# A change to a kernel

A Trainium2 kernel in raw Bass. Each change is traced through the code before it is run; then its result is given, and at the end why.

## The inputs

From the reference program:

~~~python
kernel_name = 'mk_rec_standalone_d1_rec_r8_d3ff70'
_drawn_inputs = setup_inputs
def setup_inputs(seed: int=0):
    np.random.seed(seed)
    _w = jnp.asarray
    def _rec_inputs():
        import jax
        import jax.numpy as jnp
        _rk = jax.random.key(seed)
        r_sae_features = jax.random.uniform(jax.random.fold_in(_rk, 1), (1024, 2048), jnp.float32, 0.0, 1)
        return r_sae_features
    r_sae_features = _rec_inputs()
    def _L0_rec_setup():
        import jax, jax.numpy as jnp
        import numpy as np
        B, N, D, O = (1024, 2048, 512, 512)
        key = jax.random.key(seed)
        ks = jax.random.split(key, 8)
        s = lambda k, shape, scale: jax.random.normal(k, shape, dtype=jnp.float32) * scale
        return {'sae_features': jax.random.uniform(ks[0], (B, N), dtype=jnp.float32), 'emb': s(ks[1], (N, D), 0.02), 'linear_w': s(ks[2], (O, N), 0.01), 'linear_b': s(ks[3], (O,), 0.01), 'mlp1_w': s(ks[4], (D, D), 0.04), 'mlp1_b': s(ks[5], (D,), 0.01), 'mlp2_w': s(ks[6], (O, D), 0.04), 'mlp2_b': s(ks[7], (O,), 0.01)}
    _L0_rec_all = _L0_rec_setup()
    _L0_rec_in = {k: v for k, v in _L0_rec_all.items() if k in ('emb', 'linear_w', 'linear_b', 'mlp1_w', 'mlp1_b', 'mlp2_w', 'mlp2_b')}
    del _L0_rec_all
    return {'r_sae_features': r_sae_features, 'L0_rec_emb': _L0_rec_in['emb'], 'L0_rec_linear_w': _L0_rec_in['linear_w'], 'L0_rec_linear_b': _L0_rec_in['linear_b'], 'L0_rec_mlp1_w': _L0_rec_in['mlp1_w'], 'L0_rec_mlp1_b': _L0_rec_in['mlp1_b'], 'L0_rec_mlp2_w': _L0_rec_in['mlp2_w'], 'L0_rec_mlp2_b': _L0_rec_in['mlp2_b']}
def setup_inputs(seed=0):
    import zlib
    import numpy as np
    out = dict(_drawn_inputs(seed))
    spreads = {}
    factors = {}
    for name, (base, spread) in spreads.items():
        noise = np.random.default_rng([zlib.crc32(name.encode()), seed]).standard_normal(out[name].shape)
        drawn = base * np.exp(spread * noise) if base else spread * noise
        out[name] = jnp.asarray(drawn.astype(out[name].dtype))
    for name, factor in factors.items():
        out[name] = (out[name] * factor).astype(out[name].dtype)
    return out
~~~

## The kernel

This version passes the check below. Parts that the changes do not touch are left out, as marked.

~~~python
from contextlib import ExitStack
import concourse.bass as bass
from concourse import mybir
F32 = mybir.dt.float32
F32R = mybir.dt.float32r
ALU = mybir.AluOpType
ACT = mybir.ActivationFunctionType
P = 128
PB, PA, PC, PE_, PD, PF, PG = range(7)
STEPS = 4
SL_STEPS = 7 * STEPS
A12, A21, A11, A22 = range(4)
# ... lines 13 to 15 left out
BANK_SET = {PA: 0, PB: 1, PC: 1, PE_: 0, PD: 1, PF: 0, PG: 0}
FRESH = (PA, PB, PC)
C_AT = {PB: 0, PA: 0, PD: 2, PE_: 2, PC: 6, PF: 6, PG: 4}
RING = 3
QA, QB, QE, QC, QF, QD, QG = range(7)
Q_STEPS = 7 * STEPS
Q_RING = 4
Q_FRESH = (QA, QB, QC)
MA, MC, ME, MB, MF, MD, MG = range(7)
M_BANK = {MA: 0, MC: 2, ME: 0, MB: 6, MF: 0, MD: 2, MG: 0}
# ... lines 26 to 32 stand in the diff
def build(nc, xT, emb, linT, w1T, w2T, bias, outT):
    KT, _, B = xT.shape
    D = emb.shape[2]
    DT = D // P
    NB = 512
    H = B // NB
# ... lines 39 to 45 stand in the diff
        def sem(name):
            return ctx.enter_context(nc.semaphore(name))
        RING_AT, X_AT, SIG_AT, WRAW_AT, TAU_AT, S_AT, LIN_AT = 0, 48, 112, 128, 152, 168, 184
        R12_AT, R21_AT, R11_AT = X_AT, X_AT + 16, X_AT + 32
        base = (nc.sbuf_base + 31) // 32 * 32
        ctx.enter_context(nc.sbuf_tensor("arena", [P, 200 * 256], F32))
        b_sb = ctx.enter_context(nc.sbuf_tensor("b_sb", [P, 3, DT], F32))
# ... lines 53 to 76 left out
        w2_raw = at("w2_raw", [P, DT, D], R11_AT + 8)
        w1_hi = at("w1_hi", [P, DT, D], SIG_AT, F32R)
        w1_lo = at("w1_lo", [P, DT, D], SIG_AT + 8, F32R)
        w2_hi = at("w2_hi", [P, DT, D], R21_AT + 8, F32R)
        w2_lo = at("w2_lo", [P, DT, D], RING_AT + 32, F32R)
        q_part = at("q_part", [P, 4, NB], R11_AT + 8)
        n_sum = [at("n_sum0", [P, 4, NB], R21_AT), at("n_sum1", [P, 4, NB], RING_AT + 24)]
# ... lines 84 to 86 left out
        m_at = {MA: WRAW_AT, MC: R12_AT, ME: R12_AT + 8, MB: TAU_AT, MF: RING_AT, MD: RING_AT + 8, MG: RING_AT + 16}
# ... lines 88 to 93 left out
        v_hi = at("v_hi", [P, 8, NH], RING_AT + 40, F32R)
        v_lo = at("v_lo", [P, 8, NH], WRAW_AT + 8, F32R)
        l_at = {LA: WRAW_AT, LG: TAU_AT, LC: RING_AT, LE: RING_AT + 8, LB: R12_AT + 8, LF: R12_AT, LD: RING_AT + 16}
        l_hi = [at(f"l_hi{i}", [P, 2, NB], l_at[i], F32R) for i in range(7)]
        l_lo = [at(f"l_lo{i}", [P, 2, NB], l_at[i] + 4, F32R) for i in range(7)]
        y_part = [at(f"y_part{k}", [P, 2, NB], SIG_AT + 4 * k) for k in range(3)]
        psum = ctx.enter_context(nc.psum_tensor("psum", [P, BANKS, NB], F32))
# ... lines 101 to 134 left out
        qx_lo_ready = sem("qx_lo_ready")
        qw_hi_ready = sem("qw_hi_ready")
        qw_lo_ready = sem("qw_lo_ready")
        q_step_done = sem("q_step_done")
# ... lines 139 to 143 left out
        qf_summed = sem("qf_summed")
# ... lines 145 to 158 left out
        u_ready = sem("u_ready")
        n_ready = sem("n_ready")
        t_ready = sem("t_ready")
        t_hi_ready = sem("t_hi_ready")
        t_lo_ready = sem("t_lo_ready")
        m_hi_ready = sem("m_hi_ready")
        m_lo_ready = sem("m_lo_ready")
        m_bank_summed = sem("m_bank_summed")
        m_done = sem("m_done")
        z_begun = sem("z_begun")
        z_done = sem("z_done")
# ... lines 170 to 175 stand in the diff
        v_lo_ready = sem("v_lo_ready")
        n2_ready = sem("n2_ready")
        l_hi_ready = sem("l_hi_ready")
        l_lo_ready = sem("l_lo_ready")
        l_bank_summed = sem("l_bank_summed")
        l_part_summed = sem("l_part_summed")
        l_done = sem("l_done")
        y_copied = sem("y_copied")
        y_added = [sem(f"y_added{k}") for k in range(3)]
        y_begun = sem("y_begun")
        y_ready = sem("y_ready")
        w1_hi_ready = sem("w1_hi_ready")
        w1_lo_ready = sem("w1_lo_ready")
        w2_hi_ready = sem("w2_hi_ready")
        w2_lo_ready = sem("w2_lo_ready")
# ... lines 191 to 214 left out
        def q_source(m):
            i, j = divmod(m, STEPS)
            return sig_part(j) if i == QC else x_part({QA: A11, QB: A12, QE: A11, QF: A21, QD: A12, QG: A22}[i], j)
        def f_source(p):
            i, h = divmod(p, 2)
            return {QA: f11, QB: f21, QE: f11, QC: t1, QF: f12, QD: f22, QG: f21}[i][:, 4 * h:4 * h + 4, :]
        def m_source(i):
            if i in (MA, MB, MG):
                j = {MA: 6, MB: 4, MG: 0}[i]
                return s[:, j:j + 2, :]
            k = 2 * {MC: 0, ME: 1, MF: 2, MD: 3}[i]
            return n_sum[k // 4][:, k % 4:k % 4 + 2, :]
# ... lines 227 to 234 left out
        def _(sp):
# ... lines 236 to 240 left out
            def load_w(n):
                if n >= RING and (n - RING) // STEPS in (PC, PE_):
                    sp.wait_ge(w_combined, w_combinings(n - RING))
                elif n >= RING + 2:
                    sp.wait_ge(w_lo_ready, n - RING)
                elif n == RING + 1:
                    sp.wait_ge(w1_halves_lo, 2)
                elif n == RING:
# ... lines 249 to 272 left out
            for t in range(2):
                sp.dma_start(x[:, A12 * 8 + 2 + t, :], xT[10 + t, :, 0:NB]).then_inc(x1_loaded[t], 16)
                for src, c0 in ((emb, 0), (linT, NH)):
                    sp.dma_start(w_raw[0][:, 2 + t, c0:c0 + NH], src[10 + t, :, 0:NH]).then_inc(w1_landed[t], 16)
            for n in range(2, SL_STEPS):
# ... lines 278 to 283 left out
                if n == 3:
                    sp.dma_start(b_sb[:], bias).then_inc(b_loaded, 16)
# ... lines 286 to 304 left out
            sp.wait_ge(qx_lo_ready, (QE + 1) * STEPS)
# ... lines 306 to 308 left out
            sp.wait_ge(qf_summed, 16)
            sp.dma_start(w2_raw[:], w2T.rearrange("t p n -> p t n")).then_inc(w2_loaded, 16)
            for n, (j, c0, c1) in enumerate(RESULTS):
                h, o = divmod(j, DT)
                sp.wait_ge(y_ready, n + 1)
                sp.dma_start(outT[o, :, h * NB + c0:h * NB + c1], lin[:, j, c0:c1]).then_inc(stored, 16)
            sp.wait_ge(stored, 16 * len(RESULTS))
        @block.gpsimd
        def _(gp):
            def sum_z1(j):
                gp.wait_ge(z1_begun, j + 1)
                gp.wait_ge(r_squared[A22], j + 1)
                gp.dma_start(sig_part(j), x_part(A22, j), accum_op=ALU.add).then_inc(z1_summed[j], 16)
            def sum_z3(j):
                gp.wait_ge(r_squared[A21], j + 1)
                gp.wait_ge(r_squared[A11], j + 1)
                gp.dma_start(x_part(A21, j), x_part(A11, j), accum_op=ALU.add).then_inc(z3_summed[j], 16)
            def sum_z2(j):
                gp.wait_ge(z1_summed[j], 16)
                gp.wait_ge(z3_summed[j], 16)
                gp.wait_ge(qx_lo_ready, j + 1)
                gp.dma_start(x_part(A11, j), sig_part(j), accum_op=ALU.add).then_inc(z2_summed[j], 16)
            def sum_z4(j):
                gp.wait_ge(z2_summed[j], 16)
                gp.wait_ge(qx_lo_ready, STEPS + j + 1)
                gp.dma_start(x_part(A12, j), x_part(A11, j), accum_op=ALU.add).then_inc(z4_summed[j], 16)
            def sum_t4(h):
                gp.wait_ge(t2_ready, h + 1)
                gp.wait_ge(qw_lo_ready, 2 * QB + h + 1)
                gp.dma_start(f_half(f21, h), f_half(f11, h), accum_op=ALU.add).then_inc(t4_summed[h], 16)
# ... lines 339 to 355 left out
            gp.wait_ge(q_copied, 2)
            gp.wait_ge(s_squared, 2)
            gp.dma_start(s[:, 2:4, :], q_part[:, 0:2, :], accum_op=ALU.add).then_inc(qe_summed, 16)
            gp.wait_ge(q_copied, 4)
            gp.wait_ge(s_squared, 3)
            gp.dma_start(s[:, 6:8, :], q_part[:, 2:4, :], accum_op=ALU.add).then_inc(qc_summed, 16)
            gp.wait_ge(q_copied, 6)
            gp.wait_ge(qc_summed, 16)
            gp.dma_start(s[:, 6:8, :], q_part[:, 0:2, :], accum_op=ALU.add).then_inc(qf_summed, 16)
            v11, v22 = w2_raw[:, 2:4, 0:NH], w2_raw[:, 0:2, NH:]
            gp.wait_ge(v_begun, 1)
# ... lines 367 to 379 stand in the diff
            def product(bank, sta, st, d, mov, mt, start=False, stop=False, skip=False):
                return nc.tensor.matmul(psum[:, bank, :], sta[:, st, d * P:(d + 1) * P], mov[:, mt, :],
                                        start=start, stop=stop, skip_group_check=skip)
            def three(bank, s_hi, s_lo, st, d, m_hi, m_lo, mt, start=False, stop=False, skip=False):
                product(bank, s_hi, st, d, m_hi, mt, start, skip=skip)
                product(bank, s_hi, st, d, m_lo, mt, skip=skip)
                return product(bank, s_lo, st, d, m_hi, mt, False, stop, skip=skip)
            pe.wait_ge(zeros_ready, 1)
            for _ in range(WARM_UPS):
                nc.tensor.matmul(psum[:, BANKS - 1, :], zeros[:, 0:P], zeros[:], start=True, stop=True)
            SET = BANK_SET[PB] * DT
            pe.wait_ge(x0_loaded[0], 16)
            pe.wait_ge(e0_loaded, 16)
            for d in range(2):
                mm = product(SET + d, w_raw[0], 0, d, x, A12 * 8, start=True)
            mm.then_inc(e0_used, 1)
            for n, (t, half) in enumerate(((0, 1), (1, 0), (1, 1))):
                pe.wait_ge(x0_hi_ready, t + 1)
                pe.wait_ge(w0_hi_ready, n + 1)
                for d in (2 * half, 2 * half + 1):
                    product(SET + d, sta_hi[0], t, d, mov_hi[0], t, start=t == 0)
                if t == 0:
                    pe.wait_ge(x0_lo_ready, 1)
                    for d in (2 * half, 2 * half + 1):
                        product(SET + d, sta_hi[0], t, d, mov_lo[0], t)
                pe.wait_ge(w0_lo_ready, n + 1)
                for d in (2 * half, 2 * half + 1):
                    product(SET + d, sta_lo[0], t, d, mov_hi[0], t)
                if t == 1:
                    pe.wait_ge(x0_lo_ready, 2)
                    for d in (2 * half, 2 * half + 1):
                        mm = product(SET + d, sta_hi[0], t, d, mov_lo[0], t)
            mm.then_inc(step_done, 1)
            for t in range(2):
# ... lines 414 to 421 left out
                for d in range(DT):
                    mm = product(SET + d, sta_hi[1], t, d, mov_lo[1], t)
            mm.then_inc(step_done, 1)
            for n in range(2, SL_STEPS):
# ... lines 426 to 430 left out
                for d in range(DT):
# ... lines 432 to 438 left out
                    for t in range(2):
                        mm = three(BANK_SET[i] * DT + d, sta_hi[r], sta_lo[r], t, d, mov_hi[r], mov_lo[r], t,
# ... lines 441 to 443 left out
                    if d == DT - 1:
                        mm.then_inc(step_done, 1)
                    elif j == STEPS - 1:
                        mm.then_inc(bank_summed, 1)
            for m in range(Q_STEPS):
# ... lines 449 to 453 left out
                pe.wait_ge(qx_lo_ready, m + 1)
                for d in range(2):
                    if j == 0 and i < 2:
                        pe.wait_ge(dve_evicted, dves(PD) - DT + 2 * i + d + 1)
                    elif j == 0:
                        if i == QE:
                            pe.wait_ge(q_read, d + 1)
                        elif i in (QF, QD):
                            pe.wait_ge(q_copied, {QF: 0, QD: 2}[i] + d + 1)
                        elif i == QC:
                            pe.wait_ge(u_ready, d + 1)
                        else:
                            pe.wait_ge(q_copied, 4 + d + 1)
                    for t in range(2):
                        mm = three(DT + i % 2 * 2 + d, qs_hi[p % 2], qs_lo[p % 2], m % 2 * 2 + t, d,
# ... lines 469 to 471 left out
                    if d == 1:
                        mm.then_inc(q_step_done, 1)
                    elif j == STEPS - 1:
                        mm.then_inc(q_bank_summed, 1)
            pe.wait_ge(w1_hi_ready, 1)
            pe.wait_ge(w1_lo_ready, 1)
            for i in range(7):
                pe.wait_ge(m_hi_ready, 7 if i == MG else M_SPLIT.index(i) + 1)
                pe.wait_ge(m_lo_ready, 7 if i == MG else M_SPLIT.index(i) + 1)
                if i in (MC, MF):
                    pe.wait_ge(t_hi_ready, 1 if i == MC else 2)
                    pe.wait_ge(t_lo_ready, 1 if i == MC else 2)
                if i == MB:
                    pe.wait_ge(u_ready, 4)
                for d in range(2):
                    if i in (ME, MF, MD):
                        pe.wait_ge(z_begun, {ME: 0, MD: 2, MF: 4}[i] + d + 1)
                    if i == MG:
                        pe.wait_ge(z_done, 2 + d + 1)
                    for t in range(2):
                        if i in (MA, MB, MD):
                            wt, wd = (2 if i == MA else 0) + t, d + (2 if i == MD else 0)
                            w_hi, w_lo = w1_hi, w1_lo
                        else:
                            wt, wd = 2 * {MC: 0, ME: 1, MF: 2, MG: 3}[i] + t, d
                            w_hi, w_lo = t_hi, t_lo
# ... lines 498 to 527 stand in the diff
                if i == LA:
                    pe.wait_ge(z_done, 2)
                if i == LG:
                    pe.wait_ge(u_ready, 6)
                if i == LC:
                    pe.wait_ge(z_done, 6)
                if i == LB:
# ... lines 535 to 548 stand in the diff
                            wt, wd = (2 if i == LA else 0) + t, d + (2 if i == LD else 0)
                            w_hi, w_lo = w2_hi, w2_lo
                        else:
                            wt, wd = 2 * {LC: 0, LE: 1, LF: 2, LG: 3}[i] + t, d
                            w_hi, w_lo = v_hi, v_lo
                        mm = three(L_BANK[i] + d, w_hi, w_lo, wt, wd, l_hi[i], l_lo[i], t,
                                   start=i in L_FRESH and t == 0, stop=t == 1, skip=True)
                    mm.then_inc(l_done if d == 1 else l_bank_summed, 1)
        @block.scalar
        def _(eng):
            def leading(n):
# ... lines 560 to 562 left out
                elif n > RING:
# ... lines 564 to 568 left out
                nc.scalar.copy(sta_hi[n % RING][:], w_source(n)).then_inc(w_hi_ready, 2 if n == 2 else 1)
# ... lines 570 to 575 left out
                nc.scalar.copy(mov_hi[n % RING][:], x_source(n)).then_inc(x_hi_ready, 1)
            def evict(i):
                if i == PB:
                    eng.wait_ge(b_loaded, 16)
                for d in range(DT):
# ... lines 581 to 584 left out
                    bank = psum[:, BANK_SET[i] * DT + d, :]
                    j = C_AT[i] + d % 2
                    if d < 2 and i == PG:
                        nc.scalar.activation(s[:, j, :], bank, ACT.Square).then_inc(act_evicted, 1)
                    elif d < 2:
                        nc.scalar.copy(s[:, j, :], bank).then_inc(act_evicted, 1)
                    else:
                        nc.scalar.activation(lin[:, j, :], bank, ACT.Identity, bias=b_sb[:, 0, j % DT:j % DT + 1]
# ... lines 593 to 600 left out
            def square_x(q, j):
                if q == A12:
                    eng.wait_ge(r12_loaded[j], 16)
                elif q == A11:
                    eng.wait_ge(r11_loaded[j], 16)
                elif q == A21:
# ... lines 607 to 614 left out
            def m_leading(i):
                if i == MA:
                    eng.wait_ge(qf_summed, 16)
                    eng.wait_ge(qw_lo_ready, 2 * (QD + 1))
                elif i == MC:
                    eng.wait_ge(n_ready, 1)
                    eng.wait_ge(qx_lo_ready, (QD + 1) * STEPS)
# ... lines 622 to 629 stand in the diff
            def t_leading(half):
                eng.wait_ge(t_ready, 2 * (half + 1))
                nc.scalar.copy(t_hi[:, 4 * half:4 * half + 4, :], t_raw[:, 4 * half:4 * half + 4, :]
                               ).then_inc(t_hi_ready, 1)
            def begin_z(i, z):
                for d in range(2):
                    if d == 0:
# ... lines 637 to 639 left out
                    nc.scalar.copy(z[:, d, :], psum[:, M_BANK[i] + d, :]).then_inc(z_begun, 1)
            def hidden(n, source):
                j = H_ORDER[n]
                o = j % DT
                if n // 2 != 2:
                    i = {0: LG, 1: LA, 3: LB}[n // 2]
                    nc.scalar.activation(l_hi[i][:, n % 2, :], source, ACT.Relu, bias=b_sb[:, 1, o:o + 1], scale=0.5
                                         ).then_inc(hid_hi_ready, 1)
                nc.scalar.activation(s[:, j, :], source, ACT.Relu, bias=b_sb[:, 1, o:o + 1], scale=0.5
                                     ).then_inc(hid_ready, 1)
            def begin_v():
                eng.wait_ge(t_ready, 4)
                eng.wait_ge(w1_lo_ready, 1)
                v12, v21, v22 = w2_raw[:, 2:4, NH:], w2_raw[:, 0:2, 0:NH], w2_raw[:, 0:2, NH:]
                nc.scalar.mul(v_raw[:, 0:2, :], v12, -1.0).then_inc(v_begun, 1)
# ... lines 655 to 660 stand in the diff
                nc.scalar.copy(v_hi[:, 4 * half:4 * half + 4, :], v_raw[:, 4 * half:4 * half + 4, :]
# ... lines 662 to 681 stand in the diff
                if h == 0:
                    if p < 2:
                        eng.wait_ge(step_done, SL_STEPS - 1)
                    else:
                        eng.wait_ge(q_step_done, 2 * (p - 1))
                    half = p % 2
                    if i in (QA, QB, QD):
                        eng.wait_ge(f_squared[{QA: 0, QB: 2, QD: 3}[i]], half + 1)
                    elif i == QG:
                        eng.wait_ge(t4_summed[half], 16)
                    elif i == QE:
                        eng.wait_ge(t2_ready, half + 1)
                    elif i == QC:
                        eng.wait_ge(t1_ready, half + 1)
                    else:
                        eng.wait_ge(t3_ready, half + 1)
                    if i in (QD, QG):
                        nc.scalar.mul(qs_hi[p % 2][:], f_source(p), -1.0).then_inc(qw_hi_ready, 1)
                    else:
                        nc.scalar.copy(qs_hi[p % 2][:], f_source(p)).then_inc(qw_hi_ready, 1)
                if m < 2:
                    eng.wait_ge(step_done, SL_STEPS - 2)
                elif m < Q_RING:
                    eng.wait_ge(step_done, SL_STEPS)
                else:
                    eng.wait_ge(q_step_done, m - Q_RING + 1)
                if i in (QA, QB, QG):
                    eng.wait_ge(r_squared[{QA: A11, QB: A12, QG: A22}[i]], j + 1)
                else:
                    eng.wait_ge({QE: z2_summed, QC: z1_summed, QF: z3_summed, QD: z4_summed}[i][j], 16)
                nc.scalar.copy(qm_hi[m % Q_RING][:], q_source(m)).then_inc(qx_hi_ready, 1)
            def q_copy(i):
                for j in (2, 3):
                    eng.wait_ge(z4_summed[j], 16)
                eng.wait_ge(qx_lo_ready, (QE + 1) * STEPS)
                for d in range(2):
                    if d == 0:
                        eng.wait_ge(q_bank_summed, i + 1)
                    else:
                        eng.wait_ge(q_step_done, (i + 1) * STEPS)
                    bank = psum[:, DT + i % 2 * 2 + d, :]
                    if i == QE:
                        nc.scalar.copy(q_part[:, d, :], bank).then_inc(q_copied, 1)
                    elif i == QC:
                        nc.scalar.mul(q_part[:, 2 + d, :], bank, -1.0).then_inc(q_copied, 1)
                    else:
                        eng.wait_ge(qe_summed, 16)
                        nc.scalar.mul(q_part[:, d, :], bank, -1.0).then_inc(q_copied, 1)
# ... lines 730 to 733 left out
            nc.scalar.copy(sta_hi[0][:, 0, NH:], w_raw[0][:, 0, NH:]).then_inc(w0_hi_ready, 1)
            eng.wait_ge(e1_loaded, 16)
            nc.scalar.copy(sta_hi[0][:, 1, 0:NH], w_raw[0][:, 1, 0:NH]).then_inc(w0_hi_ready, 1)
            eng.wait_ge(l1_loaded, 16)
            nc.scalar.copy(sta_hi[0][:, 1, NH:], w_raw[0][:, 1, NH:]).then_inc(w0_hi_ready, 1)
            for t in range(2):
                eng.wait_ge(w1_landed[t], 32)
                nc.scalar.copy(sta_hi[1][:, t, :], w_raw[0][:, 2 + t, :]).then_inc(w1_halves_hi, 1)
            eng.wait_ge(x_loaded[A12][2], 16)
            nc.scalar.copy(mov_hi[2][:], x_source(2)).then_inc(x_hi_ready, 2)
# ... lines 744 to 766 left out
            for m in range(Q_STEPS):
# ... lines 768 to 778 left out
                    square_f(f21, 2, 1)
                if m == 5:
                    square_f(f12, 1, 1)
                if m == 6:
                    square_f(f22, 3, 1)
                if m == 10:
# ... lines 785 to 796 stand in the diff
                    eng.wait_ge(qx_lo_ready, (QC + 1) * STEPS)
                    eng.wait_ge(w1_loaded, 16)
# ... lines 799 to 819 stand in the diff
                if n < 6:
                    eng.wait_ge(z_done, n + 1)
                    hidden(n, (z11, z22, z12)[n // 2][:, n % 2, :])
                else:
                    if n == 6:
                        eng.wait_ge(m_bank_summed, MG + 1)
# ... lines 826 to 838 stand in the diff
                i, j = divmod(n, STEPS)
                if i == PC:
                    dve.wait_ge(x_loaded[A21][j], 16)
                    dve.wait_ge(x_loaded[A22][j], 16)
                    nc.vector.tensor_tensor(sig_part(j), x_part(A21, j), x_part(A22, j), ALU.add
                                            ).then_inc(x_combined, 1)
                if i == PE_:
                    dve.wait_ge(x_loaded[A11][j], 16)
                    nc.vector.tensor_tensor(sig_part(j), sig_part(j), x_part(A11, j), ALU.subtract
                                            ).then_inc(x_combined, 1)
                if i == PD:
                    nc.vector.tensor_tensor(x_part(A12, j), x_part(A12, j), sig_part(j), ALU.subtract
                                            ).then_inc(x_combined, 1)
                if i == PF:
                    nc.vector.tensor_tensor(x_part(A11, j), x_part(A11, j), x_part(A21, j), ALU.subtract
                                            ).then_inc(x_combined, 1)
            def combine_w(n):
# ... lines 856 to 861 left out
                elif i == PE_:
                    out, a, b = tau_part(j), w_part(n, 0), tau_part(j)
                elif i == PF:
# ... lines 865 to 867 left out
                nc.vector.tensor_tensor(out, a, b, ALU.subtract).then_inc(w_combined, 1)
            def rest_w(n, source):
                dve.wait_ge(w_hi_ready, n)
                nc.vector.tensor_tensor(sta_lo[n % RING][:], source, sta_hi[n % RING][:].bitcast(F32), ALU.subtract
                                        ).then_inc(w_lo_ready, 2 if n == 2 else 1)
            def rest_x(n, source):
                dve.wait_ge(x_hi_ready, n)
                nc.vector.tensor_tensor(mov_lo[n % RING][:], source, mov_hi[n % RING][:].bitcast(F32), ALU.subtract
                                        ).then_inc(x_lo_ready, 2 if n == 2 else 1)
            def evict(i, d):
# ... lines 878 to 884 left out
                nc.vector.tensor_tensor(to, to, psum[:, BANK_SET[i] * DT + d, :], ALU.add
                                        ).then_inc(dve_evicted, 1)
            def q_rest_w(p):
                dve.wait_ge(qw_hi_ready, p + 1)
                hi = qs_hi[p % 2][:].bitcast(F32)
                if p // 2 in (QD, QG):
                    nc.vector.scalar_tensor_tensor(out=qs_lo[p % 2][:], in0=f_source(p), scalar=-1.0, in1=hi,
                                                   op0=ALU.mult, op1=ALU.subtract).then_inc(qw_lo_ready, 1)
                else:
                    nc.vector.tensor_tensor(qs_lo[p % 2][:], f_source(p), hi, ALU.subtract).then_inc(qw_lo_ready, 1)
            def q_rest_x(m):
                dve.wait_ge(qx_hi_ready, m + 1)
                nc.vector.tensor_tensor(qm_lo[m % Q_RING][:], q_source(m), qm_hi[m % Q_RING][:].bitcast(F32),
                                        ALU.subtract).then_inc(qx_lo_ready, 1)
            def q_evict(i, d):
                if d == 0:
                    dve.wait_ge(q_bank_summed, i + 1)
                else:
                    dve.wait_ge(q_step_done, (i + 1) * STEPS)
# ... lines 904 to 910 left out
                mm = nc.vector.tensor_tensor(s[:, j, :], s[:, j, :], psum[:, DT + i % 2 * 2 + d, :],
                                             ALU.add if i in (QD, QG) else ALU.subtract)
                if i in (QB, QD, QG):
                    mm.then_inc(u_ready, 1)
                else:
                    mm.then_inc(q_read, 1)
            def sum_n(k):
                n = [n_sum[i // 2][:, 2 * (i % 2):2 * (i % 2) + 2, :] for i in range(4)]
                u00, u01, u10, u11 = [s[:, 2 * i:2 * i + 2, :] for i in range(4)]
                out, a, b, op = ((n[0], u01, u00, ALU.add), (n[1], n[0], u11, ALU.subtract),
                                 (n[2], u11, u01, ALU.subtract), (n[3], u10, n[1], ALU.subtract))[k]
                nc.vector.tensor_tensor(out, a, b, op).then_inc(n_ready, 1)
            def sum_t(k):
# ... lines 924 to 930 left out
                nc.vector.tensor_tensor(out, a, b, ALU.subtract).then_inc(t_ready, 1)
            def m_rest(i):
                dve.wait_ge(m_hi_ready, M_SPLIT.index(i) + 1)
                nc.vector.tensor_tensor(m_lo[i][:], m_source(i), m_hi[i][:].bitcast(F32), ALU.subtract
                                        ).then_inc(m_lo_ready, 1)
            def t_rest(half):
                dve.wait_ge(t_hi_ready, half + 1)
                part = slice(4 * half, 4 * half + 4)
                nc.vector.tensor_tensor(t_lo[:, part, :], t_raw[:, part, :], t_hi[:, part, :].bitcast(F32), ALU.subtract
                                        ).then_inc(t_lo_ready, 1)
            def end_z(i, z, begun):
                dve.wait_ge(z_begun, begun)
                for d in range(2):
# ... lines 944 to 947 left out
                    nc.vector.tensor_tensor(z[:, d, :], z[:, d, :], psum[:, M_BANK[i] + d, :], ALU.add
                                            ).then_inc(z_done, 1)
            def sum_n2(k):
                n = [n_sum[i // 2][:, 2 * (i % 2):2 * (i % 2) + 2, :] for i in range(4)]
                h00, h01, h10, h11 = [s[:, 2 * i:2 * i + 2, :] for i in range(4)]
                out, a, b, op = ((n[0], h11, h10, ALU.add), (n[1], n[0], h01, ALU.subtract),
                                 (n[2], h01, h11, ALU.subtract), (n[3], n[1], h00, ALU.subtract))[k]
                dve.wait_ge(hid_ready, 8 if k == 3 else 6)
                if k in (1, 3):
                    dve.wait_ge(n2_ready, {1: 1, 3: 2}[k])
                nc.vector.tensor_tensor(out, a, b, op).then_inc(n2_ready, 1)
            def hid_rest(k):
                i, j, tiles = ((LG, 4, 2), (LA, 2, 4), (LB, 0, 8))[k]
                dve.wait_ge(hid_hi_ready, 2 * k + 2)
                dve.wait_ge(hid_ready, tiles)
                nc.vector.tensor_tensor(l_lo[i][:], s[:, j:j + 2, :], l_hi[i][:].bitcast(F32), ALU.subtract
                                        ).then_inc(hid_lo_ready, 1)
            def v_rest(half):
                dve.wait_ge(v_hi_ready, 2 - half)
                part = slice(4 * half, 4 * half + 4)
# ... lines 968 to 981 stand in the diff
            def first_x_hi(t):
                dve.wait_ge(x0_loaded[t], 16)
                nc.vector.tensor_copy(mov_hi[0][:, t, :], x[:, A12 * 8 + t, :]).then_inc(x0_hi_ready, 1)
            def first_x_lo(t):
                dve.wait_ge(x0_hi_ready, t + 1)
                nc.vector.tensor_tensor(mov_lo[0][:, t, :], x[:, A12 * 8 + t, :], mov_hi[0][:, t, :].bitcast(F32),
                                        ALU.subtract).then_inc(x0_lo_ready, 1)
            def first_w_lo(n, t, c0, c1):
                dve.wait_ge(w0_hi_ready, n)
                nc.vector.tensor_tensor(sta_lo[0][:, t, c0:c1], w_raw[0][:, t, c0:c1],
                                        sta_hi[0][:, t, c0:c1].bitcast(F32), ALU.subtract).then_inc(w0_lo_ready, 1)
# ... lines 993 to 999 left out
            for t in range(2):
# ... lines 1001 to 1003 left out
                nc.vector.tensor_tensor(sta_lo[1][:, t, :], w_raw[0][:, 2 + t, :], sta_hi[1][:, t, :].bitcast(F32),
                                        ALU.subtract).then_inc(w1_halves_lo, 1)
                dve.wait_ge(x1_hi_ready, t + 1)
                nc.vector.tensor_tensor(mov_lo[1][:, t, :], x[:, A12 * 8 + 2 + t, :], mov_hi[1][:, t, :].bitcast(F32),
                                        ALU.subtract).then_inc(x1_lo_ready, 1)
# ... lines 1009 to 1029 left out
            def sum_t1(h):
                dve.wait_ge(f_squared[0], h + 1)
                dve.wait_ge(f_squared[1], h + 1)
                nc.vector.tensor_tensor(f_half(t1, h), f_half(f11, h), f_half(f12, h), ALU.add).then_inc(t1_ready, 1)
            def sum_t2(h):
# ... lines 1035 to 1037 left out
                nc.vector.tensor_tensor(f_half(f11, h), f_half(f22, h), f_half(t1, h), ALU.subtract
                                        ).then_inc(t2_ready, 1)
            def sum_t3(h):
                nc.vector.tensor_tensor(f_half(f12, h), f_half(f12, h), f_half(f22, h), ALU.subtract
                                        ).then_inc(t3_ready, 1)
            for m in range(Q_STEPS):
                if m in (4, 7):
                    sum_t1(m // 7)
                if m in (5, 8):
                    sum_t2(m // 8)
                if m in (13, 14):
# ... lines 1049 to 1056 stand in the diff
                i, j = divmod(m - 5, STEPS)
                if i >= 0 and j < 2 and i not in (QE, QC, QF):
                    q_evict(i, j)
                if m == 20:
                    dve.wait_ge(w1_hi_ready, 1)
                    nc.vector.tensor_tensor(w1_lo[:], w1_raw[:], w1_hi[:].bitcast(F32), ALU.subtract
                                            ).then_inc(w1_lo_ready, 1)
            m_rest(MA)
            dve.wait_ge(u_ready, 4)
            sum_n(0)
            dve.wait_ge(n_ready, 1)
            dve.wait_ge(qf_summed, 16)
            sum_n(1)
            m_rest(MC)
# ... lines 1071 to 1080 stand in the diff
            end_z(MB, z11, 2)
            m_rest(MD)
            dve.wait_ge(q_step_done, Q_STEPS)
            w2_rest(0)
            end_z(MF, z22, 4)
            dve.wait_ge(t_lo_ready, 2)
            v_rest(1)
# ... lines 1088 to 1133 stand in the diff
    import concourse.bacc as bacc
    from concourse.bass_utils import run_bass_kernel_spmd
    def tiled(a):
        a = np.ascontiguousarray(a)
        return a.reshape(a.shape[0] // P, P, a.shape[1])
    x = np.asarray(r_sae_features)
    biases = np.stack([np.asarray(b) for b in (L0_rec_linear_b, L0_rec_mlp1_b, L0_rec_mlp2_b)])
    O = biases.shape[1]
    arrays = {
# ... lines 1143 to 1147 left out
        "bias": np.ascontiguousarray(biases.reshape(3, O // P, P).transpose(2, 0, 1)),
# ... lines 1149 to 1155 left out
~~~

## The check

Each version is built for the chip and then run in the instruction-level simulator with its race detector on. The run must end, and the outputs must be finite and agree with the reference within bounds. A version can fail by a data race, a semaphore race, a deadlock, NaN or inf, wrong values, a read of memory that it has not written, or a refusal by the build. The simulator fills memory that was never written with NaN and refuses most reads of bytes that still belong to an earlier tile.

## Change 1, to the kernel above

~~~diff
--- before.py
+++ after.py
@@ -26,7 +26,7 @@
 M_FRESH = (MA, MC, MB)
 M_SPLIT = (MA, MC, ME, MG, MB, MF, MD)
 H_ORDER = (4, 5, 2, 3, 6, 7, 0, 1)
-LA, LG, LC, LE, LB, LF, LD = range(7)
+LG, LA, LC, LE, LD, LF, LB = range(7)
 L_BANK = {LA: 6, LG: 4, LC: 2, LE: 6, LB: 0, LF: 6, LD: 2}
 L_FRESH = (LA, LG, LC, LB)
 L_LAST = 4
@@ -39,7 +39,7 @@
     BANKS = DT * H
     NH = D // 2
     assert BANKS == 8 and H == 2 and KT == 16 and DT == 4
-    RESULTS = [(j, 0, NB) for j in (0, 1, 4, 6, 5, 7, 2)] + [(3, 0, NB // 2), (3, NB // 2, NB)]
+    RESULTS = [(j, 0, NB) for j in (2, 3, 4, 6, 5, 7, 0)] + [(1, 0, NB // 2), (1, NB // 2, NB)]
     WARM_UPS = 7
     KB = 1024
     with ExitStack() as ctx:
@@ -170,6 +170,10 @@
         hid_ready = sem("hid_ready")
         hid_hi_ready = sem("hid_hi_ready")
         hid_lo_ready = sem("hid_lo_ready")
+        n3_begun = sem("n3_begun")
+        n3_summed = sem("n3_summed")
+        n32_begun = sem("n32_begun")
+        n32_summed = sem("n32_summed")
         v_begun = sem("v_begun")
         v_summed = [sem(f"v_summed{k}") for k in range(4)]
         v_hi_ready = sem("v_hi_ready")
@@ -367,13 +371,19 @@
             gp.dma_start(v_raw[:, 0:2, :], v11, accum_op=ALU.add).then_inc(v_summed[0], 16)
             gp.wait_ge(v_begun, 3)
             gp.dma_start(v_raw[:, 4:6, :], v22, accum_op=ALU.add).then_inc(v_summed[2], 16)
+            gp.wait_ge(n3_begun, 1)
+            gp.wait_ge(qf_summed, 16)
+            gp.dma_start(n_sum[1][:, 0:2, :], s[:, 6:8, :], accum_op=ALU.add).then_inc(n3_summed, 16)
             gp.wait_ge(v_summed[0], 16)
             gp.dma_start(v_raw[:, 2:4, :], v_raw[:, 0:2, :], accum_op=ALU.add).then_inc(v_summed[1], 16)
             gp.wait_ge(v_begun, 4)
             gp.wait_ge(v_summed[1], 16)
             gp.dma_start(v_raw[:, 6:8, :], v_raw[:, 2:4, :], accum_op=ALU.add).then_inc(v_summed[3], 16)
-            for k, j in enumerate((0, 4, 6)):
-                gp.wait_ge(y_copied, (2, 4, 7)[k])
+            gp.wait_ge(n32_begun, 1)
+            gp.wait_ge(hid_ready, 4)
+            gp.dma_start(n_sum[1][:, 0:2, :], s[:, 2:4, :], accum_op=ALU.add).then_inc(n32_summed, 16)
+            for k, j in enumerate((4, 0, 6)):
+                gp.wait_ge(y_copied, 2 * k + 2)
                 gp.dma_start(lin[:, j:j + 2, :], y_part[k][:], accum_op=ALU.add).then_inc(y_added[k], 16)
         @block.tensor
         def _(pe):
@@ -498,30 +508,26 @@
                         mm = three(M_BANK[i] + d, w_hi, w_lo, wt, wd, m_hi[i], m_lo[i], t,
                                    start=i in M_FRESH and t == 0, stop=t == 1, skip=i not in M_FRESH)
                     mm.then_inc(m_done if d == 1 else m_bank_summed, 1)
-            def last_halves(i):
+            def last_halves():
                 for half in range(2):
                     c0, c1 = half * NH, (half + 1) * NH
-                    if i == LC and half == 1:
-                        pe.wait_ge(y_copied, 3)
                     for t in range(2):
-                        wt, wd = (t, 3) if i == LD else (t, 1)
-                        hi, lo = (w2_hi, w2_lo) if i == LD else (v_hi, v_lo)
-                        for n, (a, b) in enumerate(((hi, l_hi[i]), (hi, l_lo[i]), (lo, l_hi[i]))):
-                            mm = nc.tensor.matmul(psum[:, L_LAST if half else L_BANK[i] + 1, c0:c1],
-                                                  a[:, wt, wd * P:(wd + 1) * P], b[:, t, c0:c1],
-                                                  start=i == LC and t == 0 and n == 0, stop=t == 1 and n == 2,
+                        for n, (a, b) in enumerate(((w2_hi, l_hi[LB]), (w2_hi, l_lo[LB]), (w2_lo, l_hi[LB]))):
+                            mm = nc.tensor.matmul(psum[:, L_LAST if half else L_BANK[LB] + 1, c0:c1],
+                                                  a[:, t, P:2 * P], b[:, t, c0:c1],
+                                                  start=t == 0 and n == 0, stop=t == 1 and n == 2,
                                                   skip_group_check=True)
                     mm.then_inc(l_done if half else l_part_summed, 1)
             pe.wait_ge(w2_hi_ready, 1)
             for i in range(7):
                 if i in (LA, LB, LD):
-                    pe.wait_ge(w2_lo_ready, {LA: 1, LB: 2, LD: 3}[i])
+                    pe.wait_ge(w2_lo_ready, {LA: 1, LD: 2, LB: 3}[i])
                 if i in (LA, LG, LB):
                     pe.wait_ge(hid_hi_ready, {LG: 2, LA: 4, LB: 6}[i])
                     pe.wait_ge(hid_lo_ready, {LG: 1, LA: 2, LB: 3}[i])
                 else:
-                    pe.wait_ge(l_hi_ready, {LC: 1, LE: 2, LF: 3, LD: 4}[i])
-                    pe.wait_ge(l_lo_ready, {LC: 1, LE: 2, LF: 3, LD: 4}[i])
+                    pe.wait_ge(l_hi_ready, {LC: 1, LE: 2, LD: 3, LF: 4}[i])
+                    pe.wait_ge(l_lo_ready, {LC: 1, LE: 2, LD: 3, LF: 4}[i])
                 if i in (LG, LC):
                     pe.wait_ge(v_hi_ready, 1 if i == LG else 2)
                     pe.wait_ge(v_lo_ready, 1 if i == LG else 2)
@@ -535,14 +541,15 @@
                     pe.wait_ge(hid_ready, 8)
                     pe.wait_ge(hid_hi_ready, 6)
                 if i == LD:
-                    pe.wait_ge(y_copied, 7)
+                    pe.wait_ge(y_copied, 6)
                 for d in range(2):
                     if i == LE:
-                        pe.wait_ge(y_copied, d + 1)
+                        pe.wait_ge(y_copied, 2 + d + 1)
                     if i == LF:
                         pe.wait_ge(y_begun, d + 1)
-                    if d == 1 and i in (LC, LD):
-                        last_halves(i)
+                    if d == 1 and i == LB:
+                        pe.wait_ge(y_copied, 1)
+                        last_halves()
                         continue
                     for t in range(2):
                         if i in (LA, LB, LD):
@@ -622,8 +629,10 @@
                 elif i == MB:
                     eng.wait_ge(u_ready, 6)
                     eng.wait_ge(qw_lo_ready, 2 * (QG + 1))
-                elif i in (ME, MF, MD):
-                    eng.wait_ge(n_ready, {ME: 2, MF: 3, MD: 4}[i])
+                elif i == MF:
+                    eng.wait_ge(n3_summed, 16)
+                elif i in (ME, MD):
+                    eng.wait_ge(n_ready, {ME: 2, MD: 3}[i])
                 if i == MG:
                     eng.wait_ge(q_step_done, Q_STEPS)
                 nc.scalar.copy(m_hi[i][:], m_source(i)).then_inc(m_hi_ready, 1)
@@ -655,6 +664,10 @@
                 nc.scalar.copy(v_raw[:, 2:4, :], v22).then_inc(v_begun, 1)
                 nc.scalar.mul(v_raw[:, 4:6, :], v12, -1.0).then_inc(v_begun, 1)
                 nc.scalar.mul(v_raw[:, 6:8, :], v21, -1.0).then_inc(v_begun, 1)
+            def begin_n3():
+                eng.wait_ge(u_ready, 4)
+                eng.wait_ge(q_step_done, Q_STEPS - 2)
+                nc.scalar.mul(n_sum[1][:, 0:2, :], s[:, 2:4, :], -1.0).then_inc(n3_begun, 1)
             def v_leading(half):
                 eng.wait_ge(v_summed[2 * half], 16)
                 eng.wait_ge(v_summed[2 * half + 1], 16)
@@ -662,20 +675,24 @@
                                ).then_inc(v_hi_ready, 1)
             def l_leading(i):
                 k = {LC: 0, LE: 1, LF: 2, LD: 3}[i]
-                eng.wait_ge(n2_ready, k + 1)
+                if i == LF:
+                    eng.wait_ge(n32_summed, 16)
+                else:
+                    eng.wait_ge(n2_ready, {LC: 1, LE: 2, LD: 3}[i])
                 nc.scalar.copy(l_hi[i][:], n_sum[k // 2][:, 2 * (k % 2):2 * (k % 2) + 2, :]).then_inc(l_hi_ready, 1)
+            def begin_n32():
+                eng.wait_ge(m_lo_ready, M_SPLIT.index(MF) + 1)
+                nc.scalar.mul(n_sum[1][:, 0:2, :], s[:, 6:8, :], -1.0).then_inc(n32_begun, 1)
             def y_copy(k):
-                i = (LA, LG, LC)[k]
+                i = (LG, LA, LC)[k]
                 o = 2 * (k // 2)
                 scale = -1.0 if i in (LG, LC) else 1.0
                 eng.wait_ge(l_bank_summed, i + 1)
                 nc.scalar.activation(y_part[k][:, 0, :], psum[:, L_BANK[i], :], ACT.Identity,
                                      bias=b_sb[:, 2, o:o + 1], scale=scale).then_inc(y_copied, 1)
                 eng.wait_ge(l_done, i + 1)
-                for bank, c0, c1 in (((L_BANK[i] + 1, 0, NH), (L_LAST, NH, NB)) if i == LC else
-                                     ((L_BANK[i] + 1, 0, NB),)):
-                    nc.scalar.activation(y_part[k][:, 1, c0:c1], psum[:, bank, c0:c1], ACT.Identity,
-                                         bias=b_sb[:, 2, o + 1:o + 2], scale=scale).then_inc(y_copied, 1)
+                nc.scalar.activation(y_part[k][:, 1, :], psum[:, L_BANK[i] + 1, :], ACT.Identity,
+                                     bias=b_sb[:, 2, o + 1:o + 2], scale=scale).then_inc(y_copied, 1)
             def q_leading(m):
                 i, j = divmod(m, STEPS)
                 p, h = divmod(m, 2)
@@ -785,12 +802,14 @@
                     evict(PG)
                 if m == 12:
                     square_sum(PF)
-                if m == 26:
-                    m_leading(MA)
+                if m == 25:
                     eng.wait_ge(t4_summed[0], 16)
                     eng.wait_ge(t4_summed[1], 16)
                     eng.wait_ge(qw_lo_ready, 2 * (QE + 1))
                     t_leading(0)
+                    t_leading(1)
+                if m == 26:
+                    m_leading(MA)
                 if m in (15, 19, 23):
                     q_copy({15: QE, 19: QC, 23: QF}[m])
                 if m == 19:
@@ -799,21 +818,21 @@
                     nc.scalar.copy(w1_hi[:], w1_raw[:]).then_inc(w1_hi_ready, 1)
             eng.wait_ge(w2_loaded, 16)
             begin_v()
-            eng.wait_ge(qx_lo_ready, (QF + 1) * STEPS)
-            nc.scalar.copy(w2_hi[:], w2_raw[:]).then_inc(w2_hi_ready, 1)
+            begin_n3()
             m_leading(MC)
             m_leading(ME)
             m_leading(MG)
+            eng.wait_ge(qx_lo_ready, (QF + 1) * STEPS)
+            nc.scalar.copy(w2_hi[:], w2_raw[:]).then_inc(w2_hi_ready, 1)
             begin_z(MA, z11)
             m_leading(MB)
-            t_leading(1)
             begin_z(MC, z22)
             m_leading(MF)
             v_leading(1)
             v_leading(0)
             begin_z(ME, z12)
             m_leading(MD)
-            eng.wait_ge(n_ready, 4)
+            eng.wait_ge(n_ready, 3)
             eng.wait_ge(m_lo_ready, M_SPLIT.index(MB) + 1)
             eng.wait_ge(m_done, MB + 1)
             for n in range(BANKS):
@@ -826,13 +845,15 @@
                     else:
                         eng.wait_ge(m_done, MG + 1)
                     hidden(n, psum[:, M_BANK[MG] + n % 2, :])
-            l_leading(LC)
+                if n == 6:
+                    l_leading(LC)
+            begin_n32()
+            y_copy(0)
             l_leading(LE)
-            y_copy(0)
+            y_copy(1)
+            l_leading(LD)
+            y_copy(2)
             l_leading(LF)
-            y_copy(1)
-            y_copy(2)
-            l_leading(LD)
         @block.vector
         def _(dve):
             def combine_x(n):
@@ -968,14 +989,14 @@
                 nc.vector.tensor_tensor(v_lo[:, part, :], v_raw[:, part, :], v_hi[:, part, :].bitcast(F32), ALU.subtract
                                         ).then_inc(v_lo_ready, 1)
             def w2_rest(k):
-                t0, c0 = ((2, 0), (0, 0), (0, NH))[k]
+                t0, c0 = ((2, 0), (0, NH), (0, 0))[k]
                 dve.wait_ge(w2_hi_ready, 1)
                 nc.vector.tensor_tensor(w2_lo[:, t0:t0 + 2, c0:c0 + NH], w2_raw[:, t0:t0 + 2, c0:c0 + NH],
                                         w2_hi[:, t0:t0 + 2, c0:c0 + NH].bitcast(F32), ALU.subtract
                                         ).then_inc(w2_lo_ready, 1)
             def l_rest(i):
                 k = {LC: 0, LE: 1, LF: 2, LD: 3}[i]
-                dve.wait_ge(l_hi_ready, k + 1)
+                dve.wait_ge(l_hi_ready, {LC: 1, LE: 2, LD: 3, LF: 4}[i])
                 nc.vector.tensor_tensor(l_lo[i][:], n_sum[k // 2][:, 2 * (k % 2):2 * (k % 2) + 2, :],
                                         l_hi[i][:].bitcast(F32), ALU.subtract).then_inc(l_lo_ready, 1)
             nc.vector.memset(zeros[:], 0.0).then_inc(zeros_ready, 1)
@@ -1049,8 +1070,11 @@
                     sum_t3(m - 13)
                 if m in (18, 19, 22, 23):
                     sum_t({18: 0, 19: 1, 22: 2, 23: 3}[m])
+                if m == 26:
+                    dve.wait_ge(q_step_done, (QF + 1) * STEPS)
+                    t_rest(0)
                 if m == 27:
-                    t_rest(0)
+                    t_rest(1)
                 if m % 2 == 0:
                     q_rest_w(m // 2)
                 q_rest_x(m)
@@ -1071,10 +1095,8 @@
             q_evict(QG, 0)
             q_evict(QG, 1)
             m_rest(ME)
-            sum_n(2)
             m_rest(MG)
             m_rest(MB)
-            t_rest(1)
             m_rest(MF)
             dve.wait_ge(u_ready, 6)
             sum_n(3)
@@ -1088,46 +1110,49 @@
             hid_rest(0)
             end_z(MD, z12, 6)
             hid_rest(1)
+            sum_n2(0)
             v_rest(0)
-            sum_n2(0)
+            l_rest(LC)
             sum_n2(1)
-            l_rest(LC)
-            sum_n2(2)
+            sum_n2(3)
             l_rest(LE)
             w2_rest(1)
-            hid_rest(2)
-            sum_n2(3)
-            l_rest(LF)
-            w2_rest(2)
             l_rest(LD)
-            dve.wait_ge(l_bank_summed, LE + 1)
-            for d in range(2):
-                if d == 1:
+            def begin_y(d):
+                if d == 0:
+                    dve.wait_ge(l_bank_summed, LE + 1)
+                else:
                     dve.wait_ge(l_done, LE + 1)
                 nc.vector.scalar_tensor_tensor(out=lin[:, 2 + d, :], in0=psum[:, L_BANK[LE] + d, :],
                                                scalar=b_sb[:, 2, 2 + d:3 + d], in1=lin[:, 2 + d, :],
                                                op0=ALU.add, op1=ALU.add).then_inc(y_begun, 1)
+            begin_y(0)
+            hid_rest(2)
+            begin_y(1)
+            l_rest(LF)
+            w2_rest(2)
             def result(j, bank, c0, c1, op):
                 if j // 2 != 1:
-                    dve.wait_ge(y_added[{0: 0, 2: 1, 3: 2}[j // 2]], 16)
+                    dve.wait_ge(y_added[{2: 0, 0: 1, 3: 2}[j // 2]], 16)
                 nc.vector.tensor_tensor(lin[:, j, c0:c1], lin[:, j, c0:c1], psum[:, bank, c0:c1], op
                                         ).then_inc(y_ready, 1)
-            dve.wait_ge(l_bank_summed, LB + 1)
-            result(0, L_BANK[LB], 0, NB, ALU.add)
-            dve.wait_ge(l_done, LB + 1)
-            result(1, L_BANK[LB] + 1, 0, NB, ALU.add)
+            dve.wait_ge(y_begun, 2)
+            dve.wait_ge(l_bank_summed, LD + 1)
+            result(2, L_BANK[LD], 0, NB, ALU.subtract)
+            dve.wait_ge(l_done, LD + 1)
+            result(3, L_BANK[LD] + 1, 0, NB, ALU.subtract)
             dve.wait_ge(l_bank_summed, LF + 1)
             result(4, L_BANK[LF], 0, NB, ALU.add)
             result(6, L_BANK[LF], 0, NB, ALU.add)
             dve.wait_ge(l_done, LF + 1)
             result(5, L_BANK[LF] + 1, 0, NB, ALU.add)
             result(7, L_BANK[LF] + 1, 0, NB, ALU.add)
-            dve.wait_ge(l_bank_summed, LD + 1)
-            result(2, L_BANK[LD], 0, NB, ALU.subtract)
-            dve.wait_ge(l_part_summed, 2)
-            result(3, L_BANK[LD] + 1, 0, NH, ALU.subtract)
-            dve.wait_ge(l_done, LD + 1)
-            result(3, L_LAST, NH, NB, ALU.subtract)
+            dve.wait_ge(l_bank_summed, LB + 1)
+            result(0, L_BANK[LB], 0, NB, ALU.add)
+            dve.wait_ge(l_part_summed, 1)
+            result(1, L_BANK[LB] + 1, 0, NH, ALU.add)
+            dve.wait_ge(l_done, LB + 1)
+            result(1, L_LAST, NH, NB, ALU.add)
 def kernel(r_sae_features, L0_rec_emb, L0_rec_linear_w, L0_rec_linear_b, L0_rec_mlp1_w, L0_rec_mlp1_b,
            L0_rec_mlp2_w, L0_rec_mlp2_b):
     import numpy as np
~~~

### Trace

1. Hunks in order.
 - L order becomes LG 0, LA 1, LC 2, LE 3, LD 4, LF 5, LB 6; `RESULTS` is reordered to 2,3,4,6,5,7,0,1a,1b.
 - Four semaphores are added.
 - gpsimd gains two accumulating DMAs into `n_sum[1][:, 0:2, :]`, and its y loop changes.
 - PE: `last_halves` now serves LB only, and several wait counts change.
 - ACT: `begin_n3`, `begin_n32`, changed m/l/y waits, `t_leading` at m=25, and the w2_hi copy later.
 - DVE: `t_rest` at m=26 and 27, `sum_n(2)` and `sum_n2(2)` removed, the w2_rest pieces swapped, and the tail reordered.

2. Third N sum. The old value was `u11 - u01`, s[6:8] minus s[2:4]. `begin_n3` writes `-s[2:4]` and the DMA adds `s[:, 6:8, :]`, so the value is equal. MF reads k=4, which is `n_sum[1][:, 0:2]`, the right place. ACT waits `u_ready` 4 (QB gives 1,2; QD gives 3,4), and `q_copy(QF)` on ACT already waited `qe_summed`. The DMA waits `n3_begun` 1 and `qf_summed` 16, and MF waits `n3_summed` 16. Producer and consumer are both held.

3. Does `begin_n3` overwrite ring bytes that PE still reads? n_sum1 starts at RING_AT+24. The wait is `q_step_done` 26, so steps 0..25 are complete. Steps 26 and 27 use moving slots 2 and 3 and stationary slot 1. The addresses of `qm_*` and `qs_*` are in left-out lines. A wait of exactly 26 fits slot 1 at that address; the printed lines show no conflict.

4. n_ready now counts sum_n(0), (1), (3) as 1, 2, 3. ME waits 2, MD waits 3, and the wait before the hidden loop is 3. No printed wait asks for 4. ACT split order MA, MC, ME, MG, MB, MF, MD equals M_SPLIT and the DVE `m_rest` order.

5. t halves. ACT at m=25 waits both t4_summed, `qw_lo_ready` 6, then t_ready 2 and 4. DVE issues the four `sum_t` at m=18,19,22,23, before its m=26 wait on t_hi_ready 1. gpsimd's t4 needs only early steps. No cycle arises. DVE's new wait `q_step_done` 20 needs only steps it has already served. The t_lo address is left out; the second half is now written at m=27 instead of after QG. Old `t_rest(0)` already ran at m=27, but the bytes of half 1 cannot be checked from print. The printed ring tenants (MF, MD, MG, n_sum1, w2_lo, v_hi) fill all 48 KiB, so t_lo is not in the ring in any evident way.

6. Does moving the w2_hi copy starve anyone? DVE `w2_rest(0)` comes after m_rest(MD), and PE waits w2_hi_ready only after all seven M products. ACT reaches the copy after `m_leading(MG)`, whose wait on q_step_done 28 depends on nothing later. `begin_n3` needs u_ready 4 and `q_step_done` 26, both supplied without ACT's later work.

7. Second use of the slot. Old n[2] = h01 - h11. `begin_n32` writes `-s[6:8]`, and the DMA adds s[2:4]; this agrees. ACT's reads of s[6:8] follow its own writes at n=4,5. Does a wait separate them? `l_leading(LC)` waits n2_ready 1, and `sum_n2(0)` waited hid_ready 6, so yes. Old readers of the slot: DVE's MF rest by `m_lo_ready` 6, ACT's own copy ordered by the same chain. The DMA waits hid_ready 4, and n=2,3 are s[2], s[3]. LF waits `n32_summed`.

8. n2 counts: sum_n2(0), (1), (3) give 1, 2, 3. LC, LE, LD wait 1, 2, 3. `sum_n2(3)` waits n2_ready 2 and hid_ready 8. l_hi order on ACT is LC, LE, LD, LF, and DVE's l_rest order is the same; the dictionaries on PE and DVE use 1, 2, 3, 4. LC's l_hi at RING_AT reuses MF's; ACT waited `m_bank_summed` MG+1, after MF in PE order. LD's l_hi reuses MG's, after `m_done` MG+1.

9. Weight pieces. w2_rest gives (2,0), (0,NH), (0,0). LA uses tiles 2,3 with columns 0..NH, count 1. LD uses wd = d+2, columns from NH, count 2. LB uses columns below NH, count 3. In `last_halves`, `a[:, t, P:2 * P]` is wd=1, matching LB with d=1.

10. PSUM banks.
 - LG banks 4,5 wait u_ready 6; LA 6,7 wait z_done 2; LC 2,3 wait z_done 6.
 - LE adds on 6,7 after y_copied 3 and 4, which are `y_copy(1)` for LA.
 - LD adds on 2,3 after y_copied 6, both copies of LC.
 - LF adds on 6,7 after y_begun 1, 2.
 - LB bank 0 waits hid_ready 8. Bank 1 takes columns 0..NH, then bank 4 takes NH..NB with start set.
 Could that start clear something live? Of the earlier L products only LG used bank 4, and `y_copied` 1 covers its single reader. The PSUM page of the Trainium skill says start clears the whole bank's bits, and both halves sit in separate banks with one start each. Bank 3 now holds full LC plus LD, so `result(3, ..., 0, NB)` reads complete data.
 - DVE reads bank 1 after l_part_summed 1 while PE writes bank 4: different banks.

11. Output mapping. LG, k=0, scale -1, bias o=0, goes to lin[4:6]; LA, k=1, scale 1, o=0, to lin[0:2]; LC, k=2, o=2, to lin[6:8]. gpsimd uses j (4,0,6) with waits 2,4,6. `result` maps row pair 2 to y_added 0, 0 to 1, and 3 to 2. lin[2:4] takes LE's bank plus bias and then subtracts LD's bank, after `y_begun` 2. Issue order of results is 2,3,4,6,5,7,0,1,1, matching RESULTS. Values hold.

12. Tail deadlock test.
 - ACT: hidden 6, l LC, hidden 7, n32, y0, l LE, y1, l LD, y2, l LF.
 - DVE: n2(0), v(0), rest LC, n2(1), n2(3), rest LE, w2(1), rest LD, y(0), hid(2), y(1), rest LF, w2(2).
 - PE LG needs hid_rest(0) and v half 1; y0 then frees l LE. PE LA frees y1 and l LD. LC needs rest LC and v(0), both before DVE blocks, and frees y2. LE finishes after y_copied 4, freeing both begin_y. LD needs rest LD and y_copied 6. LF needs l LF, whose DMA gpsimd reaches after v_summed. LB needs hid_lo_ready 3 and w2_lo_ready 3.
 Every producer precedes its consumer, so the tail drains.

13. s overwrites by `hidden`. s[4:6] at n=0: n_ready 3 and m_lo_ready 5 cover its readers. s[6:8] at n=4,5: the n3 DMA reader is covered, since ACT waited n3_summed for MF. s[0:2] at n=6: MG's rest at count 4 is covered by m_lo_ready 5.

14. Weighing: counts, banks, signs and orders agree throughout. The riskiest new access is `begin_n3` writing n_sum1 while steps 26 and 27 may run, closed by `eng.wait_ge(q_step_done, Q_STEPS - 2)` so far as print shows. Next is the earlier `t_rest(1)`, whose address is unseen. The forecast is a pass, with the remaining doubt on an ordering race in those overlays.

Verdict before the run: it passes the check (chance of passing: 82 in 100).

### Result

The version passed the check.

## Why change 1 passed

A near version failed with a data race:

~~~text
RaceCondition: Single-core race (core 0)
READ(lin_67) without proper synchronization with prior op WRITE(lin_67) which is DVE instruction #202, but this READ is only synchronized with DVE instructions through #201.
[cut]
~~~

From that version to this one:

~~~diff
--- before.py
+++ after.py
@@ -1137,4 +1137,5 @@
                 nc.vector.tensor_tensor(lin[:, j, c0:c1], lin[:, j, c0:c1], psum[:, bank, c0:c1], op
                                         ).then_inc(y_ready, 1)
+            dve.wait_ge(y_begun, 2)
             dve.wait_ge(l_bank_summed, LD + 1)
             result(2, L_BANK[LD], 0, NB, ALU.subtract)
~~~

The easiest place to break is `lin[:, 2:4, :]`. `begin_y` writes it on DVE, and `result(2, ...)` and `result(3, ...)` read it on DVE. LD now comes before LF. PE waits on `y_begun` only for LF, so `l_bank_summed` at `LD + 1` carries no news of `begin_y`. In the order that stood before, LD ran after LF, and LF's wait on `y_begun` covered both writes through PE.

The new order needs `dve.wait_ge(y_begun, 2)`, the only line by which the near version differs. Without it the checker reported a READ of `lin_67` against DVE write #202, synchronized only through #201. Likely #202 is `begin_y(0)` and #201 is `l_rest(LD)`, which PE awaited through `l_lo_ready` 3, and the read is `result(2, ...)`. The message does not name these.

The deciding rule comes from the message: a read must be synchronized with the earlier write even on one engine. The Trainium skill's VectorE page agrees that a DRAIN does not make a same-engine read-after-write safe. It also reports that one intervening DVE op removed the stale reads. Several DVE ops stand between here, so harm on a chip from the near version is unclear (not run).

The trace in hindsight. The forecast was right, but the deciding hazard was barely touched. Step 11 noted the subtraction comes "after `y_begun` 2" without asking why DVE must wait on its own write, and step 14 ranked `begin_n3` as the riskiest access.

Step 3 says the wait "fits slot 1 at that address" without saying which slot 1. Of stationary slot 1 that is false: steps 26 and 27 use it, and 26 completed steps free stationary slot 0, last used in steps 24 and 25. Moving slot 1, last used in step 25, is free by then.

Steps 3 and 5 rested on left-out addresses, of `qm_*`/`qs_*` and of `t_lo`. The pass settles both doubts for the simulator only.

To carry over. When products are reordered on PE, check each DVE read of an earlier DVE write whose ordering came only through a PE wait of a product that now runs later; DVE then needs a wait that covers the write, or an explicit drain, before the read.
